# A change to a kernel

A Trainium2 kernel in raw Bass. Each change is traced through the code before it is run; then its result is given, and at the end why.

## The inputs

From the reference program:

~~~python
kernel_name = 'mk_gnn_resnorm_d2_gnn_r8_30dd6c'
~~~

The reference program's inputs, by name, type and shape:

~~~text
x: float32 [6250, 128]
src: int32 [106250]
dst: int32 [106250]
edge_attr_3: float32 [106250, 3]
edge_type_4: int32 [106250]
edge_weight: float32 [106250]
L0_gnn_W_up0: float32 [32, 32]
L0_gnn_W_up1: float32 [32, 32]
L0_gnn_mlp_w0: float32 [8, 64]
L0_gnn_mlp_b0: float32 [64]
L0_gnn_mlp_w1: float32 [64, 64]
L0_gnn_mlp_b1: float32 [64]
L0_gnn_mlp_w2: float32 [64, 128]
L0_gnn_mlp_b2: float32 [128]
L0_gnn_W_out0: float32 [64, 32]
L0_gnn_W_out1: float32 [64, 32]
L1_gnn_W1: float32 [4, 256, 128]
L1_gnn_b1: float32 [4, 128]
L1_gnn_W2: float32 [4, 128, 128]
L1_gnn_b2: float32 [4, 128]
L1_gnn_attn_w: float32 [4, 256]
L1_gnn_attn_b: float32 [4]
L1_gnn_w_ih: float32 [384, 128]
L1_gnn_w_hh: float32 [384, 128]
L1_gnn_b_ih: float32 [384]
L1_gnn_b_hh: float32 [384]
L1_gnn_ln_gamma: float32 [128]
L1_gnn_ln_beta: float32 [128]
~~~

## The kernel

This version passes the check below. Parts that the changes do not touch are left out, as marked.

~~~python
import concourse.bass as bass
from concourse import mybir
from concourse.alu_op_type import AluOpType as ALU
from contextlib import ExitStack
P = 128
N = 6250
E = 106250
H = 128
MUL = 32
NB = 8
T = 4
WIN = 32
# ... lines 13 to 20 left out
NT = -(-N // P)
NP = NT * P
NACC = NP + 16
NACC0 = NP + P
GRP = 7
NG = NT // GRP
PW = H + 1
HID = 64
ECH = 16
SPC = STEPS // (ECH // 2)
HALF = P * TPS // 2
LN_EPS = 1e-5
OUT_OF_RANGE = 1024.0
UN = 2 * P
UNITS = 23
LAST = UN * UNITS
BOUND = (NT - 1) * P
CH = 3
CHUNKS = -(-NT // CH)
AHEAD = CHUNKS - 3 * SLOTS
END = NT - UN * UNITS // P
# ... lines 42 to 57 left out
class Own:
    def __init__(self, eng, sem):
        self.eng, self.sem, self.n = eng, sem, 0
    def did(self, ins):
        self.n += 1
        ins.then_inc(self.sem, 1)
        return self.n
    def then(self, ins):
        self.eng.wait_ge(self.sem, self.did(ins))
# ... lines 67 to 77 left out
def build(nc, a, out):
    top = ExitStack()
    with top:
        m = Mem(nc, top)
        k = dict(
            acc=m.sb("acc", [P, T * NACC]),
# ... lines 84 to 91 left out
            part=m.sb("part", [P, 1]), one=m.sb("one", [P, 1]), minus_half=m.sb("minus_half", [P, 2]),
            gate=m.sem("gate"), last_st=m.sem("last_st"),
            idx1=m.sb("idx1", [P, SLOTS, TPS], u32), idx_in1=m.sems("idx_in1", SLOTS),
        )
        dram = dict(
            emb=nc.dram_tensor("emb_d", [2 * NB, (STEPS + 1) * HALF], f32).ap(),
            length=nc.dram_tensor("length_d", [3 * ECH, SPC * HALF], bf16).ap(),
# ... lines 99 to 104 left out
            p_tab=nc.dram_tensor("p_tab_d", [NP * T, PW], f32).ap(),
# ... lines 106 to 131 left out
def first_mlp(m):
    return dict(
        h1=m.sb("h1", [P, HALF]), h2=m.sb("h2", [P, HALF]),
        ps_h=m.ps("ps_h", [P, HALF]), ps_x=m.ps("ps_x", [P, 512]), ps_w=m.ps("ps_w", [P, 2, TPS, H]),
# ... lines 136 to 159 left out
def node_views(k, later):
    at = 2 * NACC0
    v = {}
    for name, n in (("sums", 2 * UN), ("x_in", UN), ("x1", UN), ("x1_t", UN), ("p_buf", 2 * T * PW), ("w_out", 2 * H), ("bias", T * PW // 2), ("bias_r", T * PW // 2),
                    ("x_in_e", END * P), ("x1_e", END * P), ("x1_te", END * P), ("p_buf_e", END * T * PW)):
        v[name] = k["acc"][:, at:at + n]
        at = at + n
# ... lines 167 to 170 left out
    for name in ("p_buf", "p_buf_e"):
# ... lines 172 to 175 left out
    early = v["p_buf_e"].rearrange("p b n -> p (b n)")[0:3, :]
# ... lines 177 to 186 left out
    for part, tab in enumerate((w["w_p"], w["w_q"])):
# ... lines 188 to 202 left out
def split3(e, own, src, hi, mid, lo, rest):
# ... lines 204 to 207 left out
    own.then(e.tensor_copy(lo, rest))
SPANS = [slice(lo * HALF, hi * HALF) for lo, hi in ((0, SPC // 2), (SPC // 2, SPC))]
def powers(k):
    return k["acc"][:, 2 * NACC0:2 * NACC0 + SPC * HALF]
def store_powers(e, dram, k, emb_st, n):
    span = SPANS[n]
    first, steps = span.start // HALF, (span.stop - span.start) // HALF
    for g in range(ECH // 2):
        at_step = SPC * g + first
        e.dma_start(dram["emb"][:, at_step * HALF:(at_step + steps) * HALF],
                    powers(k)[2 * NB * g:2 * NB * (g + 1), span]).then_inc(emb_st, 16)
def prepare(nc, a, k, dram, w, mlp):
    with ExitStack() as ctx:
        m = Mem(nc, ctx)
        acc = k["acc"]
        cols = SPC * HALF
        at = 2 * NACC0
        emb = powers(k)
        vec = acc[:, at + cols:at + cols + 3 * TILES].rearrange("p (t c) -> p t c", c=3)
        vec2 = acc[:, at + cols + 3 * TILES:at + cols + 6 * TILES].rearrange("p (t c) -> p t c", c=3)
# ... lines 228 to 239 left out
        cleared = keys + 4096
# ... lines 241 to 247 left out
        dst_r, type_r = (acc[0:rows, n * row:(n + 1) * row] for n in range(2))
        start_r = acc[0:rows, 2 * row:2 * row + PPS]
        key_r = acc[0:rows, KEY_AT:keys].bitcast(bf16)
# ... lines 251 to 257 left out
        x_t = [vec.rearrange("p t c -> p (t c)")[:, 0:XT], acc[:, 0:XT], acc[:, row:row + XT]]
        x_t += [w["gx"][:, u].rearrange("p t f -> p (t f)")[:, 0:XT] for u in range(SLOTS)]
        own_tab = m.sb("tab", [P, OWN_TABS, GRP, H])
        y_flat = w["y"][:].rearrange("p t c -> p (t c)")
        tab = [own_tab[:, g] for g in range(OWN_TABS)]
        tab += [y_flat[:, n * XT:(n + 1) * XT].rearrange("p (t f) -> p t f", f=H) for n in range(NG - OWN_TABS)]
        by_act, by_sync = (0, 2, 4), (1, 3, 5, 6)
        ps_m = mlp["ps_w"]
        ps_b = [mlp["ps_h"], mlp["ps_x"], m.ps("ps_b", [P, HALF])]
        early = SPANS[0].stop // HALF
        mlp_ok = m.sem("mlp_ok")
        def bank(s):
            return ps_b[s % BANKS if s < early else 1 + s % 2]
        of_row, of_i, of_at = (m.sb(n, [3 * ECH, c], dt) for n, c, dt in (
            ("of_row", P, bf16), ("of_i", 1, i32), ("of_at", 1, f32)))
        of_d, of_g = (free[0:3 * ECH, 3 * TILES - (n + 1) * P:3 * TILES - n * P] for n in range(2))
        ld_len, ld_dst, ld_type, ld_vec, ld_w, ld_up, ld_b2 = (m.sem(n) for n in (
            "ld_len", "ld_dst", "ld_type", "ld_vec", "ld_w", "ld_up", "ld_b2"))
        ld_x = m.sems("ld_x", NG)
        clear, gate = m.sem("clear"), k["gate"]
        v_own, s_own, g_own = (m.sem(n) for n in ("v_own", "s_own", "g_own"))
        len_ok, exp_ok, norm_ok, root_ok, idx_ok = (m.sem(n) for n in ("len_ok", "exp_ok", "norm_ok", "root_ok", "idx_ok"))
        stored, mm_ok, tab_ok = (m.sem(n) for n in ("stored", "mm_ok", "tab_ok"))
        tab_st, len_st = m.sem("tab_st"), m.sem("len_st")
        wide_mm, centre_ok = (m.sem(n) for n in ("wide_mm", "centre_ok"))
        def load_rows_t(e, g):
            e.dma_start(x_t[g], a["x_t"][:, g * XT:(g + 1) * XT]).then_inc(ld_x[g], 16)
        with nc.Block(no_gpsimd_drain=True) as block:
            @block.sync
            def _(e):
                e.dma_start(length, a["length"].rearrange("e (q n) -> (e q) n", q=WIDE)).then_inc(ld_len, 16)
                for g in by_sync:
                    load_rows_t(e, g)
                for u in range(SLOTS):
                    e.dma_start(w["idx"][:, u, :], a["src"].bitcast(u32)[:, u * TPS:(u + 1) * TPS])\
                        .then_inc(w["idx_in"][u], 16)
                for name in ("w0", "w1", "w2", "b0", "b1"):
                    e.dma_start(w[name][:], a["mlp_" + name]).then_inc(ld_w, 16)
                e.dma_start(b2f[:].rearrange("p t n -> p (t n)"), a["mlp_b2"].to_broadcast([3, 4 * P])).then_inc(ld_b2, 16)
                by_row = [dram["length"][ECH * r:ECH * (r + 1), :].rearrange("e (q n) -> (e q) n", q=WIDE) for r in range(3)]
                for r in range(3):
                    e.wait_ge(len_ok, r + 1)
# ... lines 300 to 308 stand in the diff
                e.dma_start(dst_r.bitcast(i32), a["dst_row"]).then_inc(ld_row, 16)
                e.dma_start(type_r.bitcast(i32), a["type_row"]).then_inc(ld_row, 16)
                e.dma_start(start_r.bitcast(i32), a["start"].rearrange("o (j q) -> (o j) q", q=PPS))\
                    .then_inc(ld_row, 16)
                e.wait_ge(clear, 1)
                e.dma_start(dram["emb"][:, STEPS * HALF:], k["zero"][0:2 * NB, :]).then_inc(stored, 16)
                e.wait_ge(exp_ok, 1)
                store_powers(e, dram, k, emb_st, 0)
                e.wait_ge(exp_ok, len(SPANS))
                e.wait_ge(stored, 16 * 3)
                e.wait_ge(ld_w, 16 * 5)
            @block.scalar
            def _(e):
                def node_rows(g):
                    e.wait_ge(mm_ok, g + 1)
                    e.activation(tab[g], ps_m[:, g % 2, 0:GRP, :], ACT.Copy, scale=float(MUL) ** -0.5)\
                        .then_inc(tab_ok, 1)
                def square(s):
                    if s == 0:
                        e.wait_ge(centre_ok, 1)
                    e.wait_ge(wide_mm, s + 1)
                    e.activation(emb[:, s * HALF:(s + 1) * HALF], bank(s)[:], ACT.Square, bias=centre[:],
                                 scale=float(NB - 1)).then_inc(s_own, 1)
                def power(n):
                    e.wait_ge(s_own, spans[n].stop // HALF)
                    e.activation(emb[:, spans[n]], emb[:, spans[n]], ACT.Exp, scale=-0.5).then_inc(exp_ok, 1)
                e.dma_start(w_up[:], a["w_up"]).then_inc(ld_up, 16)
                for g in by_act:
                    load_rows_t(e, g)
                def zero(lo, hi):
                    e.activation(acc[:, lo:hi], k["zero"][:, 0:1].to_broadcast([P, hi - lo]), ACT.Copy)
                e.preload_act_table(ACT.Exp)
                e.wait_ge(clear, 1)
                zero(keys, cleared)
                for g in range(NG):
                    node_rows(g)
                for s in range(early):
                    square(s)
                power(0)
                square(early)
                square(early + 1)
                e.preload_act_table(ACT.Silu)
                layer0_silu(e, w, mlp, 1, 1)
                square(early + 2)
                layer0_silu(e, w, mlp, 2, 1)
                square(early + 3)
                e.wait_ge(norm_ok, 1)
                e.activation(norm2[:], norm2[:], ACT.Sqrt, scale=1.0 / 3.0).then_inc(root_ok, 1)
                e.preload_act_table(ACT.Silu)
                layer0_silu(e, w, mlp, 1, 2)
                square(early + 4)
                layer0_silu(e, w, mlp, 2, 2)
                square(early + 5)
                square(early + 6)
                power(1)
                e.wait_ge(idx_ok, 1)
                e.dma_start(dram["p_idx"], p_idx).then_inc(stored, 16)
                e.dma_start(dram["q_idx"], q_idx).then_inc(stored, 16)
                e.wait_ge(row_ok, 1)
                e.dma_start(dram["key_row"], key_r).then_inc(row_st, 16)
            @block.gpsimd
            def _(e):
                own = Own(e, g_own)
                own.then(e.iota(centre_i[:], pattern=[[0, 1]], base=0, channel_multiplier=1))
                own.then(e.iota(k["iota"][:], pattern=[[1, P]], base=0, channel_multiplier=0,
                                allow_small_or_imprecise_dtypes=True))
                e.memset(k["zero"][:], 0.0).then_inc(clear, 1)
                own.then(e.iota(over_i[:], pattern=[[0, 1]], base=1, channel_multiplier=1))
                own.then(e.iota(over[:], pattern=[[UN, LTILES // (2 * SLOTS * PPS) + 1], [0, SLOTS * PPS]],
                                base=-2 * UN, channel_multiplier=0, allow_small_or_imprecise_dtypes=True))
                own.then(e.iota(hit[:, 0:LTILES // 2], pattern=[[CH * P, LTILES // (2 * PPS)], [0, PPS]],
                                base=CH * P - WIN, channel_multiplier=0, allow_small_or_imprecise_dtypes=True))
                own.then(e.iota(k["part"][:], pattern=[[0, 1]], base=0, channel_multiplier=1,
# ... lines 382 to 389 stand in the diff
                                         fill=1.0, base=0, pattern=[[-1, P]], channel_multiplier=1))
                for g in range(NG):
# ... lines 392 to 397 stand in the diff
                    e.wait_ge(w["idx_in"][u], 16)
                    e.sem_inc(gate, 1)
                    gather_step(e, w["idx"], dram["node0"], w["gx"], w["landed"], u)
            @block.vector
            def _(e):
                own = Own(e, v_own)
                e.wait_ge(g_own, 2)
                own.then(e.tensor_scalar(of_i[:], centre_i[0:3 * ECH, :], ECH - 1, None, ALU.bitwise_and))
                own.then(e.tensor_scalar(of_at[:], of_i[:], float(NB), None, ALU.mult))
                own.then(e.tensor_scalar(of_d, k["iota"][0:3 * ECH, :], of_at[:], None, ALU.subtract))
                own.then(e.tensor_scalar(of_g, of_d, 0.0, None, ALU.is_ge))
                own.then(e.scalar_tensor_tensor(of_row[:], of_d, float(NB), of_g, ALU.is_lt, ALU.mult))
                own.then(e.tensor_scalar(centre_i[:], centre_i[:], NB - 1, None, ALU.bitwise_and))
                e.tensor_scalar(centre[:], centre_i[:], -1.0, None, ALU.mult).then_inc(centre_ok, 1)
                e.wait_ge(ld_len, 16)
                own.then(e.tensor_scalar(norm2[:], length, 1.0, OUT_OF_RANGE, ALU.is_gt, ALU.mult))
                own.then(e.scalar_tensor_tensor(length, length, 0.0, norm2[:], ALU.max, ALU.add))
                for r, source in enumerate((length, norm2[:], norm2[:])):
                    if r > 0:
                        own.then(e.tensor_tensor(norm2[:], length if r == 1 else norm2[:], len_parts[r - 1], ALU.subtract))
                    own.then(e.tensor_copy(len_parts[r], source))
                    e.sem_inc(len_ok, 1)
                e.wait_ge(g_own, 6)
                own.then(e.tensor_scalar(over_i[:], over_i[:], P - SLOTS, None, ALU.bitwise_and))
                own.then(e.tensor_scalar(over_r[:], over_i[:], float(UN // SLOTS), -2.0 * UN, ALU.mult, ALU.add))
                own.then(e.tensor_scalar(over_r[:], over_r[:], float(BOUND), None, ALU.min))
                own.did(e.tensor_scalar(full_r[:], k["part"][:], float(CH * P), float(CH * P - WIN), ALU.mult, ALU.add))
                own.did(e.memset(k["one"][:], 1.0))
                own.did(e.memset(w["ones"][:], 1.0))
                e.wait_ge(ld_w, 16 * 5)
                own.did(e.tensor_scalar(w["w0"][:], w["w0"][:], float(NB) ** 0.5, None, ALU.mult))
                e.wait_ge(ld_b2, 16)
                b2_all = b2f[:].rearrange("p t n -> p (t n)")
                split3(e, own, b2_all, *(part[:] for part in b2_parts), b2_all)
                for r in range(3):
                    own.then(e.tensor_scalar(b2_of[:, r:r + 1], k["part"][0:3, :], float(r), None, ALU.is_equal))
                own.then(e.tensor_scalar(w["b2"][:], b2_parts[0][:], b2_of[:, 0:1], None, ALU.mult))
                for r in range(1, 3):
                    own.then(e.scalar_tensor_tensor(w["b2"][:], b2_parts[r][:], b2_of[:, r:r + 1], w["b2"][:],
                                                    ALU.mult, ALU.add))
                e.sem_inc(mlp_ok, 1)
                e.wait_ge(ld_dst, 16 * 2)
                own.did(e.tensor_copy(dstf[:], dst_i[:]))
                own.then(e.tensor_copy(startf[:], start_i))
                pairs = "p (g t) -> p g t"
                of_step = startf[:].rearrange("p (j q) -> p j q", q=PPS)[:, :, 0]
                own.then(e.scalar_tensor_tensor(startf[:], past, float(BOUND), startf[:], ALU.min, ALU.max))
                own.then(e.tensor_tensor(startf[:], startf[:], hit[:, 0:LTILES // 2], ALU.min))
                own.did(e.tensor_copy(k["start"][:], startf[0:1, :]))
                own.did(e.tensor_tensor(w["dloc"][:].rearrange(pairs, t=TPS), dstf[:].rearrange(pairs, t=TPS),
                                        spread(of_step, 2, TPS), ALU.subtract))
                own.then(e.tensor_tensor(k["dloc"][:].rearrange(pairs, t=2), dstf[:].rearrange(pairs, t=2),
                                         spread(startf[:], 2, 2), ALU.subtract))
                e.wait_ge(ld_vec, 16)
                e.wait_ge(len_st, 16 * 3)
                for some in quarters:
                    own.did(e.tensor_tensor(vec2[:, some], vec[:, some], vec[:, some], ALU.mult))
                e.wait_ge(v_own, own.n)
                e.tensor_reduce(norm2[:], vec2, AX.X, ALU.add).then_inc(norm_ok, 1)
                e.wait_ge(ld_type, 16 * 2)
                own.then(e.tensor_copy(k["typef"][:], type_i[:]))
                own.did(e.scalar_tensor_tensor(p_idx, src_i[:], float(T), k["typef"][:], ALU.mult, ALU.add))
                own.then(e.scalar_tensor_tensor(q_idx, dstf[:], float(T), k["typef"][:], ALU.mult, ALU.add))
                e.sem_inc(idx_ok, 1)
                e.wait_ge(tab_st, 16 * NG)
                e.wait_ge(root_ok, 1)
                own.then(e.tensor_scalar(norm2[:], norm2[:], 1e-12 / 3.0 ** 0.5, None, ALU.add))
                own.then(e.reciprocal(norm2[:], norm2[:]))
                for some in quarters:
                    own.did(e.tensor_tensor(w["y"][:, some], vec[:, some], spread(norm2[:, some], 2, 3), ALU.mult))
                e.wait_ge(ld_row, 16 * 3)
                own.then(e.tensor_scalar(start_r.bitcast(i32), start_r.bitcast(i32), over_r[0:rows, :], full_r[0:rows, :],
                                         ALU.max, ALU.min))
                by_pair = "p (q n) -> p q n"
                own.then(e.tensor_tensor(dst_r.rearrange(by_pair, q=PPS), dst_r.bitcast(i32).rearrange(by_pair, q=PPS),
# ... lines 473 to 478 stand in the diff
                def node_rows(g):
                    e.wait_ge(ld_x[g], 16)
                    if g >= 2:
                        e.wait_ge(tab_ok, g - 1)
                    for t in range(GRP):
                        last = e.matmul(ps_m[:, g % 2, t, :], x_t[g][:, t * P:(t + 1) * P], w_up[:],
                                        start=True, stop=True)
                    last.then_inc(mm_ok, 1)
                def widen(s):
                    if s == 0:
                        e.wait_ge(ld_len, 16 * 2)
                    if s >= BANKS:
                        e.wait_ge(s_own, (s - BANKS if s < early else s - 2) + 1)
                    e.matmul(bank(s)[:], of_row[:], narrow[:, s * HALF:(s + 1) * HALF], start=True,
                             stop=True).then_inc(wide_mm, 1)
                e.wait_ge(clear, 1)
                for _ in range(WARM):
                    e.matmul(mlp["ps_x"][:], k["zero"][:, 0:P], k["zero"][:], start=True, stop=True)
                e.wait_ge(ld_up, 16)
                for g in range(NG):
                    node_rows(g)
                for s in range(early + 2):
                    widen(s)
                def first(j):
                    e.matmul(mlp["ps_h"][:], w["w0"][:], emb[0:2 * NB, j * HALF:(j + 1) * HALF], start=True, stop=True)\
                        .then_inc(mlp["h1_mm"], 1)
                e.wait_ge(mlp_ok, 1)
                e.wait_ge(tab_ok, NG)
                e.wait_ge(exp_ok, 1)
                first(0)
                widen(early + 2)
                layer0_second(e, w, mlp, 1)
                widen(early + 3)
                layer0_third(e, w, mlp, 0, 1)
                first(1)
                widen(early + 4)
                layer0_second(e, w, mlp, 2)
                widen(early + 5)
# ... lines 517 to 524 left out
def gather_step(e, idx, table, buf, landed, h, tiles=range(TPS)):
# ... lines 526 to 590 left out
def edges0(nc, a, k, dram, w, later, v, mlp, left):
    with ExitStack() as ctx:
        m = Mem(nc, ctx)
        idx, gx, idx_in, landed = (w[n] for n in ("idx", "gx", "idx_in", "landed"))
        emb = m.sb("emb0", [2 * NB, 2, HALF])
        msgs = [Messages(m, str(h)) for h in range(2)]
        hot = m.sb("hot0", [P, 2, TPS, P])
        stats, mv, rstd = m.sb("stats0", [P, END, 6]), m.sb("mv0", [P, END, 2]), m.sb("rstd0", [P, END])
# ... lines 599 to 605 left out
        used, half_ok, plain_ok, ws_ok, y_ok, own, sum_mm, acc_own = (
            m.sem(n) for n in ("used", "half_ok", "plain_ok", "ws_ok", "y_ok", "own0", "sum_mm", "acc_own"))
        later_ld, iota_ok, w_ok, w_own, sums_ok = (m.sem(n) for n in ("later_ld", "iota_ok", "w_ok", "w_own0",
                                                                                "sums_ok0"))
        o_mm, x_ld, x_used, own_x, var_ok, root_ok, x1_ok, t_mm, t_ok, p_mm, p_even, p_odd = (
            m.sem(n + "_0") for n in ("o_mm", "x_ld", "x_used", "own_x", "var_ok", "root_ok", "x1_ok",
                                      "t_mm", "t_ok", "p_mm", "p_even", "p_odd"))
        x1_st, xt_st, p_st, pad_st = (m.sem(n + "_0") for n in ("x1_st", "xt_st", "p_st", "pad_st"))
# ... lines 614 to 617 left out
        p_g = dram["p_tab"].rearrange("(t p y) f -> p t (y f)", p=P, y=T)
        acc = k["acc"][:, 0:2 * NACC0].rearrange("p (b n) -> p b n", b=2)
# ... lines 620 to 624 left out
        TWO, ONE = slice(0, END - 1), slice(END - 1, END)
        parts = slice(0, FIRST_PART), slice(FIRST_PART, FULL)
        with nc.Block(no_gpsimd_drain=True) as block:
            @block.sync
            def _(e):
                def load_idx(j, u):
                    e.dma_start(idx[:, u, :], src_v[:, bass.ds(j * TPS, TPS)]).then_inc(idx_in[u], 16)
                def load_emb(j, h):
                    e.wait_ge(h1_mm, j + 4)
                    e.dma_start(emb[:, h, :], dram["emb"][:, bass.ds(j * HALF + 5 * HALF, HALF)]).then_inc(emb_in[h], 16)
# ... lines 635 to 638 left out
                def store_tables(g):
                    e.wait_ge(p_even, g * 2 + 2)
                    e.sem_inc(gate_x, 1)
                    e.wait_ge(p_odd, g * 2 + 3)
                    e.sem_inc(gate_x, 1)
                    e.dma_start(p_g[:, bass.ds(g * UB, UB), :], v["p_buf"]).then_inc(p_st, 16)
# ... lines 645 to 652 left out
                def steps(i, unit, before, last=False, idx_from=0):
                    for u in range(SLOTS):
                        if not last and u >= idx_from:
                            e.wait_ge(landed[u], i * (16 * TPS) + 16 * TPS)
                            load_idx(i * SLOTS + (u + SLOTS), u)
                        if not last:
                            load_emb(i * SLOTS + u, 1 - u % 2)
                        if before and u == 1:
                            store_tables(i - (LAG + 1))
                        if unit and u == 2:
                            if not last:
                                load_x(i - (LAG - 1))
                            store_x1(i - LAG)
                        if unit and u == 3:
                            store_x1_t(i - LAG)
                def early_idx(u):
                    e.wait_ge(landed[u], 16 * TPS)
                    load_idx(SLOTS + u, u)
                for u in range(SLOTS - 2):
                    early_idx(u)
                store_powers(e, dram, k, mlp["emb_st"], 1)
                e.wait_ge(mlp["emb_st"], 16 * ECH)
                for h in range(2):
                    e.dma_start(emb[:, 1 - h, :], dram["emb"][:, (h + 3) * HALF:(h + 4) * HALF]).then_inc(emb_in[1 - h], 16)
                early_idx(SLOTS - 2)
                assert load_later(e, a, later, v, later_ld) == N_LATER
                e.dma_start(dram["x1_t"][:, NP:], k["zero"][:, 0:CHUNKS * CH * P - NP]).then_inc(pad_st, 16)
                e.sem_inc(x_used, 1)
                for s in (x1_st, xt_st, p_st):
                    e.sem_inc(s, 16)
                load_x(0)
                for u in range(SLOTS):
                    e.dma_start(k["idx1"][:, u, :], dram["p_idx"][:, u * TPS:(u + 1) * TPS]).then_inc(k["idx_in1"][u], 16)
                steps(0, False, False, idx_from=SLOTS - 1)
                with e.Fori(1, LAG) as i:
                    steps(i, False, False)
                steps(LAG, True, False)
                with e.Fori(LAG + 1, LOOPS - 1) as i:
                    steps(i, True, True)
# ... lines 692 to 718 stand in the diff
                e.wait_ge(idx_in[SLOTS - 1], 16)
                e.sem_inc(gate, 1)
                gather_step(e, idx, dram["node0"], gx, landed, SLOTS - 1)
                gather_loop(e, idx, idx_in, dram["node0"], gx, landed, used, gate, last_landed)
                left.run(e, "gpsimd", left.flag(e, "gpsimd"))
            @block.scalar
            def _(e):
                def components(j, h, tiles):
                    for t in tiles:
                        last = msgs[h].by_component(e, t, w["y"][:, bass.ds(j * TPS + t, 1), :]
                                                    .rearrange("p t c -> p (t c)"))
                    return last
                CLEAR = (T * NACC - v["end"]) // (LAG * SLOTS)
                assert CLEAR * LAG * SLOTS == T * NACC - v["end"]
                def clear_high(j):
                    e.wait_ge(mlp["emb_st"], 16 * ECH)
                    e.activation(k["acc"][:, bass.ds(j * CLEAR + v["end"], CLEAR)],
                                 k["zero"][:, 0:1].to_broadcast([P, CLEAR]), ACT.Copy)
                def copy_sums(g, added):
                    e.wait_ge(acc_own, added + 2)
                    e.wait_ge(o_mm, g + 1)
                    e.sem_inc(gate_x, 1)
                    e.activation(v["sums"], acc[:, :, bass.ds(g * UN, UN)], ACT.Copy).then_inc(sums_ok, 1)
                def clear_sums(g):
                    e.wait_ge(sums_ok, g + 1)
                    e.sem_inc(gate_x, 1)
                    e.activation(acc[:, :, bass.ds(g * UN, UN)], k["zero"][:].rearrange("p (b n) -> p b n", b=2),
                                 ACT.Copy)
                def root(value, tiles):
                    e.wait_ge(var_ok, value)
                    e.activation(rstd[:, tiles], rstd[:, tiles], ACT.Sqrt).then_inc(root_ok, 1)
                def nodes_t(g):
                    e.wait_ge(t_mm, g + 1)
                    e.wait_ge(xt_st, g * 16 + 16)
                    e.activation(v["x1_t"], ps_x[:, 0:UN], ACT.Copy).then_inc(t_ok, 1)
                def table_out(g, t, bank=ps_x[:]):
                    e.wait_ge(p_mm, g * 4 + (2 * t + 2))
                    if t == 0:
                        e.wait_ge(p_st, g * 16 + 16)
                    e.activation(v["p_buf"][:, t, HW:2 * HW], bank[:, 0:HW], ACT.Copy).then_inc(p_odd, 1)
# ... lines 759 to 795 left out
                def end_out(t):
                    e.wait_ge(p_mm, 4 * UNITS + 2 * t + 2)
                    e.activation(v["p_buf_e"][:, t, HW:2 * HW], ends[2 * t + 1][:, 0:HW], ACT.Copy).then_inc(p_odd, 1)
                table_out(UNITS - 1, 0, unit_bank[1])
                root(UNITS + 1, TWO)
                table_out(UNITS - 1, 1, unit_bank[3])
                end_copy(0, TWO)
                root(UNITS + 2, ONE)
                flag = left.flag(e, "scalar")
                end_out(0)
                end_copy(1, ONE)
# ... lines 807 to 810 left out
            def _(e):
# ... lines 812 to 828 left out
                def nodes_out(g):
                    e.wait_ge(sums_ok, g + 1)
                    e.wait_ge(p_odd, g * 2 + 1)
# ... lines 832 to 839 left out
                def table(g, t, b):
                    if b == 1:
                        e.wait_ge(p_even, g * 2 + (t + 1))
                    elif t == 1:
                        e.wait_ge(p_odd, g * 2 + 2)
# ... lines 845 to 847 left out
                def end_sums(added, part, tiles):
                    e.wait_ge(acc_own, added)
                    for t in range(tiles.start, tiles.stop):
                        last = node_sums(acc[:, :, LAST + t * P:LAST + (t + 1) * P], ps_a[:, 0, t - tiles.start, :])
# ... lines 852 to 898 left out
                e.sem_inc(p_odd, 1)
# ... lines 900 to 911 left out
                end_sums(STEPS + 1, 0, TWO)
# ... lines 913 to 920 left out
                e.wait_ge(p_even, 2 * UNITS - 1)
                end_turn(0, TWO)
                unit_half(3)
                end_sums(STEPS + 3, 1, ONE)
                e.wait_ge(t_ok, UNITS + 1)
                e.wait_ge(p_odd, 2 * UNITS)
                end_half(0)
                e.wait_ge(p_even, 2 * UNITS)
                end_half(1)
                e.wait_ge(p_odd, 2 * UNITS + 1)
                end_half(2)
                end_turn(1, ONE)
# ... lines 933 to 938 left out
            def _(e):
# ... lines 940 to 943 left out
                def add(j, h, part=0):
                    e.load([reg], k["start"][0:1, bass.ds(j * PPS, 1)])
                    at = acc[:, :, bass.ds(e.snap(reg, min_val=0, max_val=N), P)]
# ... lines 947 to 974 left out
                def table_out(g, t, bank=ps_x[:]):
# ... lines 976 to 978 left out
                    e.tensor_tensor(v["p_buf"][:, t, 0:HW], bank[:, 0:HW], v["bias_r"], ALU.add).then_inc(p_even, 1)
                def weights(own_w):
                    w_out, w_p, w_q = v["w_out"], later["w_p"], later["w_q"]
                    e.wait_ge(later_ld, 16 * N_LATER)
                    own_w.did(e.tensor_copy(v["bias_f"][:, :, H], later["att_b"][:]))
# ... lines 984 to 994 left out
                        own_w.then(e.tensor_scalar(row_of[:, r:r + 1], k["part"][0:3, :], float(r), None, ALU.is_equal))
# ... lines 996 to 1003 left out
                def hits():
                    own_w = Own(e, w_own)
                    own_w.did(e.scalar_tensor_tensor(k["key"][:], k["typef"][:], float(WIN), k["dloc"][:],
# ... lines 1007 to 1081 left out
                e.memset(k["acc"][:, KEY_AT:KEY_AT + TPS * P // 2], 0.0).then_inc(acc_own, 1)
# ... lines 1083 to 1100 left out
                residual(v["x1_e"][:, TWO, :], ps_a[:, 0, 0:END - 1, :], v["x_in_e"][:, TWO, :], (pad_st, 32), UNITS, TWO)
                add(STEPS - 1, 1)
                last_second(1)
                normalise(v["x1_e"], UNITS, TWO)
                table_out(UNITS - 1, 1, unit_bank[2])
                add(STEPS - 1, 1, 1)
                residual(v["x1_e"][:, ONE, :], ps_a[:, 0, 0:1, :], v["x_in_e"][:, ONE, :], (pad_st, 32), UNITS + 1, ONE)
                normalise(v["x1_e"], UNITS + 1, ONE)
                flag = left.flag(e, "vector")
                for t in range(END):
                    e.wait_ge(p_mm, 4 * UNITS + 2 * t + 1)
                    e.tensor_tensor(v["p_buf_e"][:, t, 0:HW], ends[2 * t][:, 0:HW], v["bias_r"], ALU.add)\
                        .then_inc(p_even, 1)
                left.run(e, "vector", flag)
class Turns:
    def __init__(self, turn, gate):
        self.turn, self.gate = turn, gate
    def length(self, plan):
        return sum(x[0] * self.length(x[1]) if isinstance(x[0], int) else 1 for x in plan)
    def emit(self, e, name, plan, done=0, index=()):
        for x in plan:
            if isinstance(x[0], int):
                count, body = x
                size = self.length(body)
                with e.Fori(0, count) as r:
                    self.emit(e, name, body, r * size + done, (*index, r))
                done = done + count * size
            else:
                who, work = x
                if who == name:
                    e.wait_ge(self.turn, done + 1)
                    e.sem_inc(self.gate, 1)
                    work(e, index).then_inc(self.turn, 1)
                done = done + 1
class Left:
    def __init__(self, k, m, layer, plan):
        self.k, self.layer, self.turns = k, layer, Turns(m.sem("turn"), m.sem("turn_gate"))
        self.plan = [(who, lambda e, _: e.nop()) for who in ("gpsimd", "scalar", "tensor", "vector")] + plan
    def flag(self, e, name):
        flag = e.alloc_register(f"left{self.layer}_{name}")
        e.load([flag], self.k["n_left"][0:1, self.layer:self.layer + 1])
        return flag
# ... lines 1143 to 1149 stand in the diff
    e.wait_ge(sem, value)
    e.sem_inc(turn_nop, 1)
    return e.nop()
def gather_all(e, idx, table, buf, sem):
    for t in range(TPS):
        e.indirect_dma_start(out=buf[:, t, :], out_offset=None, in_=table,
                             in_offset=bass.IndirectOffsetOnAxis(ap=idx[:, t:t + 1], axis=0)).then_inc(sem, 16)
def leftover0(nc, a, k, dram, w, v):
    with ExitStack() as ctx:
        m = Mem(nc, ctx)
        idx, emb = m.sb("idx_l", [P, TPS], u32), m.sb("emb_l", [2 * NB, HALF])
        gx, msgs = m.sb("gx_l", [P, TPS, H]), Messages(m, "_l")
        h1, h2 = m.sb("h1_l", [P, HALF]), m.sb("h2_l", [P, HALF])
        hot, at_node = m.sb("hot_l", [P, TPS, P]), m.sb("at_node", [P, TPS])
        ps_h, ps_w, ps_a = m.ps("ps_hl", [P, HALF]), m.ps("ps_wl", [P, TPS, H]), m.ps("ps_al", [P, 2, P])
        dst = m.sb("dst_l", [P, TPS], i32)
        x_row, x1_t, p_buf = m.sb("x_row_l", [P, H]), m.sb("x1_tl", [P, P]), m.sb("p_buf_l", [P, 1, T * PW])
        stats, mv, rstd = (m.sb(n + "_l", [P, c]) for n, c in (("stats", 6), ("mv", 2), ("rstd", 1)))
        ps_p, out_l = m.ps("ps_pl", [P, 2, 512]), m.sem("out_l")
        p_g = dram["p_tab"].rearrange("(t p y) f -> p t (y f)", p=P, y=T)
        in_l, gather_l, nop = m.sem("in_l"), m.sem("gather_l"), m.sem("nop_l")
        src_v = a["src"].bitcast(u32)
        acc = k["acc"][:, 0:2 * NACC0].rearrange("p (b n) -> p b n", b=2)
        wt, x = tiles_of(ps_w[:]), tiles_of(gx[:])
        def load(e, index):
            j, = index
            e.dma_start(emb[:], dram["emb"][:, bass.ds(j * HALF, HALF)]).then_inc(in_l, 16)
            e.dma_start(idx[:], src_v[:, bass.ds(j * TPS, TPS)]).then_inc(in_l, 16)
            e.dma_start(dst[:], a["dst"][:, bass.ds(j * TPS, TPS)]).then_inc(in_l, 16)
            return arrived(e, in_l, j * 48 + 48, nop)
        def gather(e, index):
            gather_all(e, idx, dram["node0"], gx, gather_l)
            return arrived(e, gather_l, index[0] * (16 * TPS) + 16 * TPS, nop)
        def messages(e, index):
            e.tensor_copy(at_node[:], dst[:])
            msgs.ws_product(e, wt, x[:, :, 0, :])
            msgs.w0_product(e, wt, x[:, :, 0, :])
            msgs.w2_product(e, wt, x[:, :, 1:4, :])
            return msgs.vy_product(e, x[:, :, 1:4, :], w["y"][:, bass.ds(index[0] * TPS, TPS), :])
# ... lines 1189 to 1201 left out
        def add(e, index):
            at = acc[:, :, bass.ds(index[1] * P, P)]
# ... lines 1204 to 1224 left out
        def store(e, index):
# ... lines 1226 to 1228 left out
            e.dma_start(p_g[:, bass.ds(index[0], 1), :], p_buf[:]).then_inc(out_l, 16)
            return arrived(e, out_l, index[0] * 48 + 48, nop)
        every_node = [
            ("sync", load_nodes),
            ("scalar", lambda e, index: e.activation(v["sums"][:, :, 0:P], acc[:, :, bass.ds(index[0] * P, P)], ACT.Copy)),
# ... lines 1234 to 1249 left out
        return Left(k, m, 0, [("vector", lambda e, _: e.memset(k["acc"][:, 0:2 * NACC0], 0.0)), (STEPS, [
# ... lines 1251 to 1259 left out
            (NT, [("vector", match), ("tensor", sums), ("vector", add)]),
        ]), (NT, every_node), ("vector", lambda e, _: e.memset(k["acc"][:], 0.0))])
def leftover1(nc, a, k, dram, w, out):
    with ExitStack() as ctx:
# ... lines 1264 to 1273 left out
        acc = k["acc"][:].rearrange("p (t n) -> p t n", t=T)
# ... lines 1275 to 1311 left out
        def add(e, index):
            at = acc[:, :, bass.ds(index[1] * P, P)]
# ... lines 1314 to 1322 left out
        def node_sums(e, index):
            nodes = bass.ds(index[0] * P, P)
            for t in range(T):
                e.matmul(ps_g[:, 0:P], w["w2"][:, t, :], acc[:, t, nodes], start=t == 0, stop=False)
# ... lines 1327 to 1374 left out
        return Left(k, m, 1, [("gpsimd", lambda e, _: e.memset(k["acc"][:], 0.0)),
# ... lines 1376 to 1380 left out
            (NT, [("vector", match), ("vector", match_type), ("tensor", sums), ("vector", add)]),
        ]), (NT, every_node)])
# ... lines 1383 to 1387 left out
def edges1(nc, k, dram, later, nodes, out, left):
    with ExitStack() as ctx:
# ... lines 1390 to 1406 left out
        iota, part = ps_row[:, 2 * PPS * WIN:2 * PPS * WIN + P], ps_row[:, 3 * P:3 * P + 1]
# ... lines 1408 to 1410 left out
        (used, hot_ok, hx_ok, e_mm, pre_ok, score_ok, hid_ok, sc_ok, sum_mm, acc_own, score_own, zero_ok) = (
            m.sem(n + "_1") for n in ("used", "hot_ok", "hx_ok", "e_mm", "pre_ok", "score_ok", "hid_ok",
                                      "sc_ok", "sum_mm", "acc_own", "score_own", "zero_ok"))
# ... lines 1414 to 1431 left out
        first_buf = k["acc"][:, 2 * NACC0:first_end].rearrange("p (b n) -> p b n", n=T * PW)
# ... lines 1433 to 1440 left out
        acc = k["acc"][:].rearrange("p (t n) -> p t n", t=T)
# ... lines 1442 to 1455 left out
        minus_half = k["minus_half"]
        def own_count(g, z):
            return 0 if z is last_rest else g
        def own_f_count(g, z):
            return own_count(g, z) * OWN_F - (1 if z is first_rest else 0)
        with nc.Block(no_gpsimd_drain=True) as block:
            def load_windows(e, regs, j, h):
                for p, start in enumerate(run_starts(e, k, j, regs)):
                    e.dma_start(win[:, h, p, :], dram["q_tab"][bass.ds(start * T, P), :]).then_inc(win_in[h], 16)
            def load_row(e, j, h):
                e.dma_start(key_row[:, h, :], dram["key_row"][bass.ds(j, 1), :].to_broadcast([P, TPS * P]))\
                    .then_inc(row_in[h], 16)
            def load_idx(e, j, u):
                e.dma_start(idx[:, u, :], dram["p_idx"][:, bass.ds(j * TPS, TPS)]).then_inc(idx_in[u], 16)
            @block.sync
            def _(e):
                regs = start_registers(e, "window")
                def load_xq(c):
                    e.dma_start(xq[c % 2], dram["x1_t"][:, c * (CH * P):(c + 1) * (CH * P)]).then_inc(xq_ld[c % 2], 16)
                def next_xq(c):
                    if c + 2 < CHUNKS:
                        e.wait_ge(q_mm, 2 * CH * (c + 1))
                        load_xq(c + 2)
                def store_first(c):
                    next_xq(c)
                    e.wait_ge(q_ev, 2 * CH * (c + 1) + 2)
                    if c >= CH:
                        e.wait_ge(q_first[c % CH], 16 * (c // CH))
                    e.dma_start(q_g[:, c * CH:(c + 1) * CH, :], first_buf[:, c * CH:(c + 1) * CH, :])\
                        .then_inc(q_first[c % CH], 16)
                def store_table(c):
                    for s in range(CH):
                        if s == CH - 1:
                            next_xq(c)
                        e.wait_ge(q_ev, 2 * (CH * c + s) + 4)
                        e.dma_start(q_g[:, c * CH + s, :], q_buf[:, s, :]).then_inc(q_st[s], 16)
                for s in q_st:
                    e.sem_inc(s, 16)
                for c in range(2):
# ... lines 1495 to 1501 stand in the diff
                store_first(0)
                for h in range(2):
                    e.wait_ge(hx_ok, h + 1)
                    load_row(e, h + 2, h)
                e.wait_ge(q_first[0], 16)
                load_windows(e, regs, 0, 0)
                store_first(1)
                e.wait_ge(q_first[1], 16)
                load_windows(e, regs, 1, 1)
                for u in range(2):
                    early_idx(u)
                for c in range(2, AHEAD):
                    if c == AHEAD - 1:
                        early_idx(2)
                    store_first(c)
                early_idx(3)
                for c in range(AHEAD, CHUNKS):
                    store_table(c)
                for s in range(CH):
                    e.wait_ge(q_st[s], 16 * (CHUNKS - AHEAD + 1))
                def load_x_t(g, n, z):
                    e.dma_start(z["x_t"][:, 0:n], dram["x1_t"][:, bass.ds(g * UN, n)]).then_inc(xt_ld, 16)
                def load_x_row(g, n, z):
                    e.dma_start(z["x_row"][:, 0:n // P, :], x1_g[:, bass.ds(g * (UN // P), n // P), :]).then_inc(xr_ld, 16)
                def store(g, n, z):
                    e.wait_ge(y_ok, g + 1)
                    e.dma_start(out_g[:, bass.ds(g * (UN // P), n // P), :], z["mid"][:, 0:n // P, :]).then_inc(y_st, 16)
                for s in (xt_used, xr_used):
                    e.sem_inc(s, 1)
                e.sem_inc(y_st, 16)
                e.wait_ge(xt_used, 1)
                load_x_t(0, UN, usual)
                e.wait_ge(xr_used, 1)
                load_x_row(0, UN, usual)
                with e.Fori(1, UNITS) as g:
                    e.wait_ge(xt_used, g + 1)
                    load_x_t(g, UN, usual)
                    store(g - 1, UN, usual)
                    e.wait_ge(xr_used, g + 1)
# ... lines 1541 to 1679 left out
            def _(e):
# ... lines 1681 to 1687 left out
                def node_sums(g, n, steps_done, z=usual):
# ... lines 1689 to 1693 left out
                    for t in range(T):
                        e.matmul(z["sums"][:, 0:n], w2[:, t, :], acc[:, t, nodes], start=t == 0, stop=False)
# ... lines 1696 to 1809 left out
            def _(e):
# ... lines 1811 to 1822 left out
                def adds(j, h):
                    starts = run_starts(e, k, j, regs)
                    e.wait_ge(sum_mm, j + 1)
                    for p in range(PPS):
                        at = acc[:, :, bass.ds(starts[p], WIN)]
# ... lines 1828 to 1834 left out
                def clear_first(lo, hi):
                    for c in range(lo, hi):
                        e.wait_ge(q_first[c % CH], 16 * (c // CH + 1))
                    some = slice(lo * CH, hi * CH)
# ... lines 1839 to 1998 left out
                e.tensor_copy(part, k["part"][:]).then_inc(iota_ok, 1)
# ... lines 2000 to 2006 left out
                sums0 = k["acc"][:, 0:2 * NACC0].rearrange("p (b n) -> p b n", b=2)
# ... lines 2008 to 2050 left out
def lay_out(np, inputs):
# ... lines 2052 to 2061 left out
    arrays = {
        "x": flat(inputs["x"], 0.0, NP),
        "x_t": flat(inputs["x"], 0.0, NP).reshape(P, NT, H).transpose(2, 1, 0).reshape(H, NP),
# ... lines 2065 to 2071 left out
        "length": length.transpose(0, 3, 1, 2, 4).reshape(ECH, SPC * HALF),
# ... lines 2073 to 2089 left out
    for half in range(2):
        lo, hi = HID * half, HID * (half + 1)
        arrays["mlp_w0"][NB * half:NB * (half + 1), lo:hi] = inputs[L0 + "mlp_w0"]
        arrays["mlp_w1"][lo:hi, lo:hi] = inputs[L0 + "mlp_w1"]
        arrays["mlp_w2"][lo:hi, P * half:P * (half + 1)] = inputs[L0 + "mlp_w2"]
# ... lines 2095 to 2099 left out
~~~

## The check

Each version is built for the chip and then run in the instruction-level simulator with its race detector on. The run must end, and the outputs must be finite and agree with the reference within bounds. A version can fail by a data race, a semaphore race, a deadlock, NaN or inf, wrong values, a read of memory that it has not written, or a refusal by the build. The simulator fills memory that was never written with NaN and refuses most reads of bytes that still belong to an earlier tile. The race detector takes semaphore waits and drains, with what follows from them, as order. Queue order serves between TensorE's matmuls and transposes, except in the row-tile case below; on another engine it does not order a compute instruction's write after an earlier compute instruction's read, whatever the distance. It also counts as data races, when nothing orders them, two engines on one PSUM bank and 32-partition quadrant, reads included; two matmuls from different row tiles of one tiling mode into one bank and quadrant; and two Pool instructions in which different Q7 cores both read or both write the same 16 partitions, the cores being counted from each operand's start partition. A wait on an engine's compute instruction covers its earlier compute instructions. Most reads of SBUF or PSUM bytes last written under another tensor's name are refused, padding included.

## Change 1, to the kernel above

~~~diff
--- before.py
+++ after.py
@@ -300,9 +300,9 @@
                     e.dma_start(by_row[r], len_parts[r]).then_inc(len_st, 16)
                 e.wait_ge(len_st, 16 * 3)
                 e.dma_start(narrow, dram["length"]).then_inc(ld_len, 16)
+                e.wait_ge(tab_st, 16 * NG)
                 e.dma_start(dst_i[:], a["dst"]).then_inc(ld_dst, 16)
                 e.dma_start(start_i, a["start"][:, 0:LTILES // 2].to_broadcast([P, LTILES // 2])).then_inc(ld_dst, 16)
-                e.wait_ge(tab_st, 16 * NG)
                 e.dma_start(vec, a["vec"]).then_inc(ld_vec, 16)
                 e.dma_start(type_i[:], a["type"]).then_inc(ld_type, 16)
                 e.dma_start(src_i[:], a["src"]).then_inc(ld_type, 16)
@@ -382,8 +382,6 @@
                                 allow_small_or_imprecise_dtypes=True))
                 e.memset(w["b2_1"][:], 0.0)
                 e.memset(k["minus_half"][:], -0.5)
-                for lo in range(cleared, at, HALF):
-                    e.memset(acc[:, lo:min(lo + HALF, at)], 0.0)
                 node0_g = dram["node0"].rearrange("(p t) f -> p t f", p=P)
                 own.then(e.memset(k["ident"][:], 0.0))
                 own.then(e.affine_select(out=k["ident"][:], in_=k["ident"][:], compare_op=ALU.not_equal,
@@ -392,6 +390,8 @@
                     e.wait_ge(tab_ok, g + 1)
                     e.sem_inc(gate, 1)
                     e.dma_start(node0_g[:, g * GRP:(g + 1) * GRP, :], tab[g]).then_inc(tab_st, 16)
+                for lo in range(cleared, at, HALF):
+                    own.did(e.memset(acc[:, lo:min(lo + HALF, at)], 0.0))
                 e.wait_ge(tab_st, 16 * NG)
                 e.sem_inc(gate, 1)
                 for u in range(SLOTS - 1):
@@ -473,6 +473,7 @@
                                          spread(start_r.bitcast(i32), 2, 2 * P), ALU.subtract))
                 own.then(e.scalar_tensor_tensor(key_r, dst_r, float(T), type_r.bitcast(i32), ALU.mult, ALU.add))
                 e.sem_inc(row_ok, 1)
+                e.wait_ge(g_own, 8 + len(range(cleared, at, HALF)))
                 own.did(e.memset(acc[:, 0:KEY_AT], 0.0))
             @block.tensor
             def _(e):
@@ -692,27 +693,27 @@
                 e.dma_start(v["x_in_e"], x_g[:, NT - END:NT, :]).then_inc(pad_st, 16)
                 steps(LOOPS - 1, True, True, last=True)
                 store_tables(UNITS - 1)
-                def store_end(part, tiles, rows_st):
+                def store_end(part, tiles):
                     columns = slice(tiles.start * P, tiles.stop * P)
-                    for t in range(tiles.start, tiles.stop):
-                        e.wait_ge(p_even, 2 * UNITS + 1 + t)
-                        e.wait_ge(p_odd, 2 * UNITS + 2 + t)
-                        e.dma_start(p_g[:, NT - END + t, :], v["p_buf_e"][:, t, :]).then_inc(pad_st, 16)
                     e.wait_ge(x1_ok, UNITS + part + 1)
                     e.dma_start(x1_g[:, NT - END + tiles.start:NT - END + tiles.stop, :], v["x1_e"][:, tiles, :])\
-                        .then_inc(rows_st, 16)
+                        .then_inc(k["last_st"], 16)
                     e.wait_ge(t_ok, UNITS + part + 1)
                     e.dma_start(dram["x1_t"][:, LAST + columns.start:LAST + columns.stop], v["x1_te"][:, columns])\
-                        .then_inc(rows_st, 16)
+                        .then_inc(k["last_st"], 16)
                 flag = left.flag(e, "sync")
-                store_end(0, TWO, pad_st)
-                store_end(1, ONE, k["last_st"])
+                for t in range(END):
+                    e.wait_ge(p_even, 2 * UNITS + 1 + t)
+                    e.wait_ge(p_odd, 2 * UNITS + 2 + t)
+                    e.dma_start(p_g[:, NT - END + t, :], v["p_buf_e"][:, t, :]).then_inc(pad_st, 16)
+                store_end(0, TWO)
+                store_end(1, ONE)
                 e.wait_ge(later_ld, 16 * N_LATER)
                 for h in range(2):
                     e.wait_ge(emb_in[h], 16 * (STEPS // 2 - 1))
                 for s in (x1_st, xt_st, p_st):
                     e.wait_ge(s, 16 * (UNITS + 1))
-                e.wait_ge(pad_st, 16 * (4 + END))
+                e.wait_ge(pad_st, 16 * (2 + END))
                 left.run(e, "sync", flag)
             @block.gpsimd
             def _(e):
@@ -1143,7 +1144,7 @@
     def run(self, e, name, flag):
         with e.If_ne(flag, 0):
             if name == "sync":
-                e.wait_ge(self.k["last_st"], 32)
+                e.wait_ge(self.k["last_st"], 64)
                 e.sem_inc(self.turns.turn, 1)
             self.turns.emit(e, name, self.plan)
 def arrived(e, sem, value, turn_nop):
@@ -1495,7 +1496,7 @@
                     load_xq(c)
                 for h in range(2):
                     load_row(e, h, h)
-                e.wait_ge(k["last_st"], 32)
+                e.wait_ge(k["last_st"], 64)
                 def early_idx(u):
                     e.wait_ge(landed[u], 16 * TPS)
                     load_idx(e, SLOTS + u, u)
~~~

### Trace

1. The hunks in order.
   - Sync in `prepare`: `wait_ge(tab_st, 16 * NG)` moves above the `dst_i` and `start_i` loads.
   - Pool in `prepare`: the memsets of `acc[:, cleared:at]` leave the place before `ident`. They return after the seven `tab[g]` stores, each inside `own.did` (`g_own` +1).
   - Vector in `prepare`: new wait `g_own >= 8 + len(range(cleared, at, HALF))` before `memset(acc[:, 0:KEY_AT])`.
   - Sync in `edges0`: the three `p_buf_e` stores come first, then `store_end` for TWO and ONE. All four row stores now count on `last_st`, and the final `pad_st` wait becomes 16 * (2 + END).
   - `Left.run` and `edges1` sync: the `last_st` wait goes from 32 to 64.

2. Can the earlier `tab_st` wait on sync close a cycle? `tab_st` comes from Pool stores waiting for `tab_ok` g+1. That comes from ScalarE `node_rows`, which waits for `mm_ok`; TensorE waits for `ld_x[g]`, `ld_up`, `clear`. Sync issues its loads (groups 1, 3, 5, 6) at its start, ScalarE issues 0, 2, 4 and `w_up`, and Pool increments `clear` early. TensorE's `tab_ok` g-1 is met by group g-2. None of these needs `ld_dst`. Vector waits for `ld_dst` only after `sem_inc(mlp_ok, 1)` and after all `len_ok` increments. No cycle.

3. Does the later `dst_i`/`start_i` load meet a new reader? Vector reads both only after `wait_ge(ld_dst, 16 * 2)`, and both loads still increment that semaphore. A load moved later behind completed stores gains order only.

4. The count on `g_own`. Pool's `own` instructions are `centre_i` 1, `k["iota"]` 2, `over_i` 3, `over` 4, `hit` 5, `part` 6, `ident` memset 7, `affine_select` 8. Vector's existing `wait_ge(g_own, 6)` before reading `part` agrees. The `clear` memset uses another semaphore, and the `b2_1` and `minus_half` memsets have none. The new memsets make 8 + count, exactly the waited total. `cleared` and `at` are in the scope of `prepare`.

5. Can the wait hang vector? Pool reaches the memsets after `tab_ok` 7, which needs nothing that vector does late. Vector has itself waited for `tab_st` 16 * NG earlier, so only memsets remain. It completes.

6. Does the late memset overwrite live data in `cleared..at`? NT = 49, NP = 6272, NACC0 = 6400, so `at` = 12800. The printed users `x_t[1]`, `x_t[2]`, `dst_r`, `type_r`, `start_r` and `key_r` lie at or below `keys`; `emb`, `vec` and `vec2` start at `at` or above. ScalarE's `zero(keys, cleared)` is disjoint. Lines 228 to 257 are partly left out, so other views cannot be listed. However, the only later clear shown in this block covers 0:KEY_AT, and the sums need zeros in `cleared..at`, so the passing layout left that range alone after its early memset. No printed line places a buffer there.

7. Who first touches the zeroed range afterwards? In `edges0`, vector `add` does read-modify-write on `acc`. Vector has passed the new wait on every memset, which fixes that order without relying on Pool's end of block. ScalarE `copy_sums` waits for `acc_own`, and TensorE `end_sums` likewise. `acc_own` is incremented by vector instructions issued after that wait, so the order carries over. The same wait observes the final value of `g_own` before its scope ends.

8. Did the removed block carry order for others? It held no wait and no increment. `own.then` on `ident` still covers `b2_1` and `minus_half`. The new neighbours are a `tab[g]` DMA issue before and a `tab_st` wait after; the memsets touch neither `tab` nor `gx`. All memsets start at partition 0 on disjoint columns, so no two Q7 cores meet on one range of partitions.

9. `pad_st` arithmetic. END = 49 - 46 = 3. Printed increments are the `x1_t` pad store and `x_in_e` (2), then three `p_buf_e` stores: 5 * 16 = 80 = 16 * (2 + END). The old total was 2 + 3 + 2 = 7 = 4 + END. Could vector's `(pad_st, 32)` be met by a wrong increment? The first `p_buf_e` store needs `p_even` 2 * UNITS + 1, produced by vector's end loop after both residuals. It cannot be.

10. Does the new order of end stores deadlock? Waits for t = 0, 1, 2 are `p_even` 47, 48, 49 and `p_odd` 48, 49, 50; the `p_odd` offset comes from `e.sem_inc(p_odd, 1)`. No printed producer waits for the row stores. `x1_ok` 24, 25 and `t_ok` 24, 25 are still waited before the matching stores. Nothing closes a loop.

11. TWO's row stores may now be in flight when `edges0` ends. Who overwrites their sources? From 12800 the views add up thus: `sums` to 13312, `x_in` 13568, `x1` 13824, `x1_t` 14080, `p_buf` 15112, `w_out` 15368, `bias` 15626, `bias_r` 15884, `x_in_e` 16268, `x1_e` 16652, `x1_te` 17036. In `edges1`, `first_buf` starts at 12800 with 516 columns a tile. Tile 6 begins at 15896, and tiles 6 to 8 (chunk 2) run to 17444. TWO's sources, 16268..16524 and 16652..16908, lie in tiles 6 and 7. Is chunk 2 held back? Its `xq` arrives through `load_xq(2)`, called by `next_xq(0)` in `store_first(0)`, which sync issues after `wait_ge(k["last_st"], 64)`. The matmuls and evacuations of chunk 2 follow that load. Chunks 0 and 1 end at 15896, below 16268. Ordered.

12. DRAM side: `load_xq(0)` and `load_xq(1)` precede the `last_st` wait and read columns 0..768. TWO's columns start at LAST = 5888 and are first read in chunk 15, after the wait. The early columns are covered by `xt_st` at 16 * (UNITS + 1). `load_x_t` and `load_x_row` come later on sync. `p_tab` is covered by the `pad_st` and `p_st` waits.

13. `clear_first` waits for `q_first` of its chunks, which follow the same wait. If leftovers run, sync adds the first turn only after `last_st` 64, so the whole-`acc` memset also follows the stores. Four increments of 16 give 64; no printed wait still uses 32. Lines left out cannot be checked for one.

14. Weighing. The changed semaphore totals agree, and no cycle appears. The riskiest new access is the TWO row stores reading `x1_e` and `x1_te` past the block's end, closed by `e.wait_ge(k["last_st"], 64)` before `store_first(0)`. Next is the late Pool memset, closed by the `g_own` wait. The remaining doubt is the omitted views near `cleared`. The forecast is a pass.

Verdict before the run: it passes the check (chance of passing: 88 in 100).

### Result

The version passed the check.

## Why change 1 passed

A near version failed with a data race:

~~~text
RaceCondition: Single-core race (core 0)
READ(acc) without proper synchronization with prior op WRITE(acc) which is Pool instruction #24, but this READ is only synchronized with Pool instructions through #16.
Prior Instruction I-213 :  PL Memset out=[dt.float32@acc_set+6660:[[25152, 128], [1, 512]]] mode=Const constant=0 
Current Instruction I-4495 : DVE TensorTensor out=[dt.float32@acc_set:R[DVE_tmp_4498][[25152, 128], [6400, 2], [1, 128]]] in=[dt.float32@acc_set:R[DVE_tmp_4498][[25152, 128], [6400, 2], [1, 128]], dt.float32@ps_a_set+512:[[1024, 128], [1, 256]]] op=AluOpType.add  update:S[acc_own]++1
~~~

From that version to this one:

~~~diff
--- before.py
+++ after.py
@@ -392,5 +392,5 @@
                     e.dma_start(node0_g[:, g * GRP:(g + 1) * GRP, :], tab[g]).then_inc(tab_st, 16)
                 for lo in range(cleared, at, HALF):
-                    e.memset(acc[:, lo:min(lo + HALF, at)], 0.0)
+                    own.did(e.memset(acc[:, lo:min(lo + HALF, at)], 0.0))
                 e.wait_ge(tab_st, 16 * NG)
                 e.sem_inc(gate, 1)
@@ -474,4 +474,5 @@
                 own.then(e.scalar_tensor_tensor(key_r, dst_r, float(T), type_r.bitcast(i32), ALU.mult, ALU.add))
                 e.sem_inc(row_ok, 1)
+                e.wait_ge(g_own, 8 + len(range(cleared, at, HALF)))
                 own.did(e.memset(acc[:, 0:KEY_AT], 0.0))
             @block.tensor
~~~

The easiest break was the order between the moved Pool memsets and the first VectorE read-modify-write of `acc` in `edges0`. They used to stand before `own.then(e.memset(k["ident"][:], 0.0))`. Pool waited on that instruction before issuing the table stores, and VectorE waits `e.wait_ge(tab_st, 16 * NG)`, so that chain covered them. Now they follow the stores, and `tab_st` says nothing about them.

The near version had plain memsets and no VectorE wait. Its message names that pair: Memset I-213, Pool #24, 512 columns from offset 6660, against the DVE add I-4495, synchronized with Pool only through #16. The block uses `no_gpsimd_drain=True`, and the message shows that its end did not supply the order.

Here `own.did` gives each memset an increment of `g_own`. Eight counted instructions precede them, so `e.wait_ge(g_own, 8 + len(range(cleared, at, HALF)))` is met only after the last. Later VectorE adds follow that wait. The deciding rule is the check's: semaphore waits, with what follows from them, count as order. The message applies it.

The other risk, row stores still in flight when `edges0` ends, is closed by `e.wait_ge(k["last_st"], 64)`. Its absence was not run.

On a chip. No chip run of this version is shown, and a pass in the simulator leaves that open.

The trace in hindsight. The forecast was right. Step 7 decided it, with the count of eight in step 4: VectorE passes the wait on every memset before `add`. The near version's message confirms that step's order is needed. Step 14 ranked the row stores first and this memset second; both closures hold on the printed lines. Step 6 rested on left-out lines for the views near `cleared`, and on unprinted values of `row`, `KEY_AT` and `keys`. Step 11 could not see where `xq` and other `edges1` buffers lie. The pass settles both doubts for the simulator only.

To carry over. When Pool memsets move behind the DMA stores whose semaphore used to cover them, check that a wait or an explicit drain, with what follows from it, still orders them before the first engine to touch those bytes, as their own increments and the wait for the full count do here, above all in a block with `no_gpsimd_drain=True`.
